# A change to a kernel

A Trainium2 kernel in raw Bass. Each change is traced through the code before it is run; then its result is given, and at the end why.

## The inputs

From the reference program:

~~~python
kernel_name = 'mk_flamingo_gated_d4_seqx_r8_63cf46'
~~~

The reference program's inputs, by name, type and shape:

~~~text
x: float32 [4, 256, 128]
ctx_1024: float32 [4, 1601, 128]
ctxb_2048x8: float32 [4, 1601, 8]
mask_1x1xSxS2_bk1: bool [1, 1, 256, 1601]
g_xattn: float32 [4]
g_ffn: float32 [4]
L0_xattn_Wq: float32 [128, 128]
L0_xattn_bq: float32 [128]
L0_xattn_Wk: float32 [128, 128]
L0_xattn_bk: float32 [128]
L0_xattn_Wv: float32 [128, 128]
L0_xattn_bv: float32 [128]
L0_xattn_Wo: float32 [128, 128]
L0_xattn_bo: float32 [128]
L0_ffn_W_fc: float32 [512, 128]
L0_ffn_ln_w: float32 [512]
L0_ffn_ln_b: float32 [512]
L0_ffn_W_proj: float32 [128, 512]
L1_xattn_q_w: float32 [128, 128]
L1_xattn_q_b: float32 [128]
L1_xattn_k_w: float32 [128, 128]
L1_xattn_k_b: float32 [128]
L1_xattn_v_w: float32 [128, 128]
L1_xattn_v_b: float32 [128]
L1_xattn_kg_w: float32 [128, 128]
L1_xattn_kg_b: float32 [128]
L1_xattn_vg_w: float32 [128, 128]
L1_xattn_vg_b: float32 [128]
L1_xattn_out_w: float32 [128, 128]
L1_xattn_out_b: float32 [128]
L1_xattn_gate: float32 []
L1_ffn_Wr: float32 [128, 8]
L1_ffn_W1: float32 [8, 128, 512]
L1_ffn_b1: float32 [8, 512]
L1_ffn_W2: float32 [8, 512, 128]
L1_ffn_b2: float32 [8, 128]
L2_xattn_wq: float32 [128, 128]
L2_xattn_wk: float32 [128, 128]
L2_xattn_wv: float32 [128, 128]
L2_xattn_wo: float32 [128, 128]
L2_ffn_w_freq_real: float32 [128, 128]
L2_ffn_w_freq_imag: float32 [128, 128]
L2_ffn_bias: float32 [128]
L3_xattn_Wq: float32 [128, 128]
L3_xattn_Wk: float32 [128, 128]
L3_xattn_Wv: float32 [128, 128]
L3_xattn_Wo: float32 [128, 128]
L3_ffn_gate_w: float32 [128, 8]
L3_ffn_gate_b: float32 [8]
L3_ffn_w1: float32 [8, 128, 256]
L3_ffn_b1: float32 [8, 256]
L3_ffn_w2: float32 [8, 256, 128]
L3_ffn_b2: float32 [8, 128]
~~~

## The kernel

This version passes the check below. Parts that the changes do not touch are left out, as marked.

~~~python
from contextlib import ExitStack
import concourse.bass as bass
from concourse import mybir
F32 = mybir.dt.float32
F16 = mybir.dt.float16
U8 = mybir.dt.uint8
ALU = mybir.AluOpType
ACT = mybir.ActivationFunctionType
AX = mybir.AxisListType
P = 128
B, S, D = 4, 256, 128
H, DH = 16, 8
S2 = 1601
TOK = B * S
LAYERS = 4
NT = TOK // P
QT = S // P
HG = 4
UNITS = B * H // HG
PAUSE = 2
PAIRS = HG // 2
R = 32
KQ = 3 * DH
# ... lines 24 to 30 left out
WSCALE = 256.0
FULL = S2 // P
TAIL = S2 - FULL * P
KT = FULL + 1
LKT = S // P
VW = D
E1, HID0, HID1, HID3 = 8, 512, 512, 256
# ... lines 38 to 43 left out
    banks = [f % size for f in range(n)]
# ... lines 45 to 47 left out
class Run:
    def __init__(self, index, layer, nk, mask, before):
        self.index, self.layer, self.nk, self.mask = index, layer, nk, mask
        self.ctx = {0: 0, 2: 1, 3: 2, 4: 3}.get(index)
        self.local = nk == S
        self.turn, self.ahead = (0, 5) if self.local else (3, 7)
# ... lines 54 to 61 left out
        self.banks = ring(2 * self.fills, 3)
# ... lines 63 to 66 left out
        self.fill0 = before.fill0 + UNITS * before.fills if before else 0
        self.step0 = before.step0 + UNITS * before.kt if before else 0
# ... lines 69 to 75 left out
    def rows(self, h):
        return slice(0, P) if self.local else slice(2 * R * h, 2 * R * h + 2 * R)
# ... lines 78 to 88 left out
    def use(self, n, k, first=False):
        return self.use0 + (k - (k > self.turn) if first else n * self.uses - 1 + k)
    def slot(self, par, k, first=False):
        return (k - (k > self.turn) if first else par + 1 + k) % 2
    def pieces(self, first=False):
        return [(k, None if k == self.turn else k - (k > self.turn)) for k in range(self.uses) if not (first and k == self.turn)]
def runs():
    out = []
    for layer, nk, mask in ((0, S2, False), (1, S, False), (1, S2, False), (2, S2, False), (3, S2, True)):
        out.append(Run(len(out), layer, nk, mask, out[-1] if out else None))
# ... lines 99 to 104 stand in the diff
FREE_UP, FREE_HID, FREE_ACC, FREE_W = 4, 3, 8, 4
ROUTE_V = [(3, 12, 0), (15, 24, 12)]
# ... lines 107 to 111 left out
SQ = {n: i for i, (n, _) in enumerate(SQUARE)}
# ... lines 113 to 120 left out
ZCOL = _at
# ... lines 122 to 127 left out
NROW = _at
WQ = ["L0_xattn_Wq", "L1_xattn_q_w", "L2_xattn_wq", "L3_xattn_Wq"]
WO = ["L0_xattn_Wo", "L1_xattn_out_w", "L2_xattn_wo", "L3_xattn_Wo"]
WK = ["L0_xattn_Wk", "L1_xattn_k_w", "L1_xattn_kg_w", "L2_xattn_wk", "L3_xattn_Wk"]
WV = ["L0_xattn_Wv", "L1_xattn_v_w", "L1_xattn_vg_w", "L2_xattn_wv", "L3_xattn_Wv"]
BQ = ["L0_xattn_bq", "L1_xattn_q_b", None, None]
BK = ["L0_xattn_bk", "L1_xattn_k_b", "L1_xattn_kg_b", None, None]
BV = ["L0_xattn_bv", "L1_xattn_v_b", "L1_xattn_vg_b", None, None]
BO = ["L0_xattn_bo", "L1_xattn_out_b", None, None]
def flamingo(nc, a, out):
    ctx = ExitStack()
    with ctx:
        def sb(name, shape, dt=F32):
            return ctx.enter_context(nc.sbuf_tensor(name, shape, dt))
        def sem(name):
            return ctx.enter_context(nc.semaphore(name))
# ... lines 144 to 153 left out
        rows = sb("rows", [1, NROW])
# ... lines 155 to 157 left out
        ctxT = sb("ctxT", [P, 2, S2])
        k1c = sb("k1c", [P, 2, S2 + 1], F16)
        k2c = sb("k2c", [P, 2, S2 + 1], F16)
        v_all = sb("v_all", [P, B, KT, VW])
# ... lines 162 to 166 left out
        q2c = sb("q2c", [P, TOK], F16)
        kp1 = [sb(f"kp1_{i}", [P, S2 + 1], F16) for i in range(2)]
        kp2 = [sb(f"kp2_{i}", [P, KT * P], F16) for i in range(2)]
        qp1 = [sb(f"qp1_{i}", [P, HG, S], F16) for i in range(2)]
        qp2 = [sb(f"qp2_{i}", [P, HG, S], F16) for i in range(2)]
        vg = [sb(f"vg_{i}", [P, KT, HG, R]) for i in range(2)]
        early_mem = [sb(f"early_{i}", [P, 2, HG, S]) for i in range(2)]
# ... lines 174 to 182 left out
        on_loc = sb("on_loc", [P, NT, D])
# ... lines 184 to 191 left out
        lgate = sb("lgate", [P, 3])
# ... lines 193 to 198 left out
        a12 = sb("a12", [P, 2, D])
# ... lines 200 to 227 left out
        maskX = wsq[:, 0:SQ["L3_xattn_Wq"], :].rearrange("p k d -> p (k d)").bitcast(F16)[:, 0:KT * S].rearrange(
            "p (k q) -> p k q", q=S)
        masked = [m.bitcast(F16)[:, 0:2 * (S2 // 4 + 1)].rearrange("p (z n) -> p z n", z=2)
                  for m in (wfcT[:, :], wprT[:, :, :].rearrange("p c d -> p (c d)"))]
# ... lines 232 to 245 stand in the diff
               for part in range(2)] for i in range(2)]
        ws = [[[free16[:, (16 + 4 * i + 2 * k + part) * 512:(17 + 4 * i + 2 * k + part) * 512] for part in range(2)]
# ... lines 248 to 253 stand in the diff
        pa = [ctx.enter_context(nc.psum_tensor(f"score_ring_{i}", [P, 2, 512], F32)) for i in range(2)]
        pe_ = [ctx.enter_context(nc.psum_tensor(f"exp_ring_{i}", [P, 512], F32)) for i in range(3)]
        po = ctx.enter_context(nc.psum_tensor("pv_bank", [P, 512], F32))
        PB = [pa[0][:, 0, :], pa[0][:, 1, :], pa[1][:, 0, :], pa[1][:, 1, :],
              pe_[0][:, :], pe_[1][:, :], pe_[2][:, :], po[:, :]]
        ctxT_d = dram("ctxT_d", [B, P, S2], F32)
        k_d = [dram(f"k_d{r.index}", [UNITS, P, r.nk], F16) for r in RUNS]
# ... lines 261 to 263 left out
        q_units = q_d.rearrange("(u i) n -> u (i n)", i=HG)[:, 0:P * HG * S].rearrange("u (p i q) -> u p i q", p=P, i=HG)
# ... lines 265 to 267 left out
        dconst = sem("dconst")
        padded0, padded, q_zero = sem("padded0"), sem("padded"), sem("q_zero")
        w_turned, w_kept = sem("w_turned"), sem("w_kept")
        prep_v = sem("prep_v")
        prep_a = sem("prep_a")
        prep_p = sem("prep_p")
        ctx_t, ctx_e = sem("ctx_t"), sem("ctx_e")
        prep_w, prep_p0, f_ve, f_rs, r_acc = [sem(n) for n in ("prep_w", "prep_p0", "f_ve", "f_rs", "r_acc")]
        ctx_in, ctx_out, c_ld, k_out, in1, in1x, in2, m_in, e_w = [
# ... lines 277 to 284 stand in the diff
        mask_t, mask_e, prep_m, mask_x = [sem(n) for n in ("mask_t", "mask_e", "prep_m", "mask_x")]
        fill, exped = sem("fill"), sem("exped")
        pv, o_ok, vg_ok = sem("pv"), sem("o_ok"), sem("vg_ok")
        o_t, o_rec, o_inv, o_n, o_add, on_t, on_e, y_ps, y_t, x_ok = [
            sem(n) for n in ("o_t", "o_rec", "o_inv", "o_n", "o_add", "on_t", "on_e", "y_ps", "y_t", "x_ok")]
        f_up, f_act, f_st0, f_st, f_n, f_t, f_ht, f_dn, f_x = [
            sem(n) for n in ("f_up", "f_act", "f_st0", "f_st", "f_n", "f_t", "f_ht", "f_dn", "f_x")]
        r_ps, r_v, r_a, r_ct, r_cc, r_b = [sem(n) for n in ("r_ps", "r_v", "r_a", "r_ct", "r_cc", "r_b")]
        e_up, e_act, e_dn, e_acc, e_b = [sem(n) for n in ("e_up", "e_act", "e_dn", "e_acc", "e_b")]
# ... lines 294 to 297 left out
        sq = lambda name: wsq[:, SQ[name], :]
        col = lambda name, k=0: cols[:, (COL[name] if name else ZCOL) + k:(COL[name] if name else ZCOL) + k + 1]
        row = lambda name, n: spread[:, ROW[name or "zero"]:ROW[name or "zero"] + n]
        def ln_at(layer, ffn):
            return 2 * layer + ffn
        def query_rows(b, part):
            heads = q_d[HG * 4 * b:HG * 4 * b + HG * 4, 0:R * HG * S].rearrange("u (r c) -> u r c", r=R)
            return heads[:, DH * part:DH * part + DH, 0:S]
        @block.sync
        def _(sp):
            sp.dma_start(x[:, :, :], a["x"].rearrange("b (t p) d -> p (b t) d", p=P)).then_inc(ld_x, 16)
            def ctx_load(b):
                if b >= 2:
                    sp.wait_ge(ctx_t, 4 * (b - 1))
                sp.dma_start(ctx_raw[:, b % 2, 0:FULL, :],
                             a["ctx_1024"][b, 0:FULL * P, :].rearrange("(t p) d -> p t d", p=P)
                             ).then_inc(ctx_in[b % 2], 16)
                sp.dma_start(ctx_raw[0:TAIL, b % 2, FULL, :], a["ctx_1024"][b, FULL * P:S2, :]
                             ).then_inc(ctx_in[b % 2], 16)
# ... lines 317 to 344 left out
            def split_rows(dst, b, part):
                v = dst[4 * b:4 * b + 4].rearrange("g (i r) n -> (g i) r n", r=R)
                return v[:, DH * part:DH * part + DH, :]
            def constant_rows(r):
                for b in range(B):
                    sp.dma_start(k_d[r.index][4 * b:4 * b + 4].rearrange("g (i r) n -> (g i) r n", r=R)[:, KQ:R, :],
# ... lines 351 to 399 stand in the diff
                sp.wait_ge(k_1, 4 * (n + 1))
                for part in (0, 2):
# ... lines 402 to 421 stand in the diff
            def loads_start(r):
                pass1(r, 0, 0)
# ... lines 424 to 429 stand in the diff
                    sp.sem_inc(passed_sp, 1)
                    sp.wait_ge(in2[par], IN_DMAS * (r.u0 + n - par + 2))
                    sp.sem_inc(passed_sp, 1)
                    if r.local:
                        sp.dma_start(qp2[par][KQ:KQ + 1, :, :], ms[par][:, :]).then_inc(m_in[par], 16)
                        return
                    for h in range(PAIRS):
                        lo = 2 * R * h + KQ
# ... lines 438 to 458 left out
            def experts(l, which, w_up_d, w_dn_d, hid):
                cc = hid // P
                with sp.Fori(0, E1 // 2) as t:
                    for k in range(2):
                        sp.wait_ge(e_w2, FREE_W - 2 + 2 * (E1 * which + 2 * t + k))
                        sp.dma_start(w_up[k][:, 0:hid], w_up_d[2 * t + k]).then_inc(e_w[k], 16)
# ... lines 465 to 481 stand in the diff
                    experts(l, 1, a["L3_ffn_w1"], a["L3_ffn_w2"], HID3)
            sp.wait_ge(x_ok, 2 * NT * LAYERS)
# ... lines 484 to 486 left out
        def _(pool):
# ... lines 488 to 520 left out
            def expert_bias(which, hid, bcol):
                cc = hid // P
                biases = cols[:, COL[bcol]:COL[bcol] + E1 * cc].rearrange("p (e c) -> p e c", c=cc)
                with pool.Fori(0, E1 // 2) as t:
                    for k in range(2):
# ... lines 526 to 528 left out
                        pool.sem_inc(passed_p, 1)
                        pool.tensor_scalar(wus[k][0][:, 0:hid], w_up[k][:, 0:hid], WSCALE, None, ALU.mult
# ... lines 531 to 536 stand in the diff
                    pool.wait_ge(lv_ok, NT)
                else:
                    pool.wait_ge(v_ok, 4 * B * (r.ctx + 1))
                def copy(b, g, par):
                    src = v[:, b, :, R * g:R * g + R].rearrange("p k (j d) -> p k j d", d=DH)
                    if r.layer == 0:
                        pool.tensor_tensor(vg[par][:, :, :, 0:DH], src,
                                           gate[:, b, :].unsqueeze(2).unsqueeze(3).broadcast_to([P, KT, HG, DH]),
                                           ALU.mult).then_inc(vg_ok, 1)
# ... lines 546 to 551 left out
                for g in range(2, 4):
                    pool.wait_ge(pv, FREE_PT + r.step0 + (g - 1) * r.kt)
                    copy(0, g, g % 2)
                with pool.Fori(1, B) as b:
                    for g in range(4):
                        pool.wait_ge(pv, FREE_PT + r.step0 + (4 * b + g - 1) * r.kt)
                        copy(b, g, g % 2)
# ... lines 559 to 571 stand in the diff
                    for r in RUNS[1:3]:
                        for b in range(B):
                            pool.dma_start(
                                k_d[r.index][4 * b:4 * b + 4].rearrange("g (i r) n -> (g i) r n", r=R)[:, KQ:R, :],
                                one16[:, 0:r.nk]).then_inc(padded, 16)
                    pool.wait_ge(prep_v, 3)
                for r in RUNS:
# ... lines 579 to 587 stand in the diff
                    for m in range(2):
                        half = slice(4 * m, 4 * m + 4)
                        pool.wait_ge(f_st, 4 * (m + 1))
                        pool.tensor_scalar(var_eps[:, half], mv[:, half, 1], LN_EPS, None, ALU.add
# ... lines 592 to 596 left out
        def _(act):
# ... lines 598 to 641 left out
            def ctx_turned(b):
                if b >= 2:
                    act.wait_ge(ctx_out[b % 2], 16 * (b // 2))
                for m in range(4):
                    k = min(4 * P, S2 - m * 4 * P)
                    act.wait_ge(ctx_t, 4 * b + m + 1)
                    act.activation(ctxT[:, b % 2, m * 4 * P:m * 4 * P + k], PB[4 + m][:, 0:k], ACT.Copy
                                   ).then_inc(ctx_e, 1)
            def normT(s):
# ... lines 651 to 656 stand in the diff
                for b in range(B):
                    n = B * g + b
                    if r.layer == 0:
                        if b == 2:
                            weights()
                        if b:
                            ctx_turned(b)
                    if n >= 2:
                        act.wait_ge(k_out[b % 2], 48 * (n // 2))
                    for c in range(4):
                        lo = c * w + min(c, 1)
                        act.wait_ge(k_ps, 4 * n + c + 1)
                        act.activation(k1c[:, b % 2, lo:lo + w + (c == 0)], PB[c][:, 0:w + (c == 0)], ACT.Identity,
                                       bias=col(BK[r.index])).then_inc(k_1, 1)
                    for c in range(0 if BV[r.index] else 4):
                        k = 4 if c < 3 else 1
                        pr = P if c < 3 else TAIL
                        act.wait_ge(v_ps, 4 * n + c + 1)
                        act.activation(v_all[0:pr, b, 4 * c:4 * c + k, :],
                                       PB[4 + c][0:pr, 0:k * VW].rearrange("p (k d) -> p k d", k=k), ACT.Copy
                                       ).then_inc(v_ok, 1)
            def q_split(l):
# ... lines 679 to 685 stand in the diff
                for m in range(2):
                    act.wait_ge(lk_ps, m + 1)
                    act.activation(lk1[:, m * 512:m * 512 + 512], PB[2 + m], ACT.Identity,
                                   bias=col(BK[LOCAL])).then_inc(lk_1, 1)
            def attention(r):
                def evac(n):
                    act.wait_ge(pv, FREE_PT + r.step0 + (n + 1) * r.kt)
                    act.activation(o_all[:, n, :], po[:, 0:S], ACT.Copy).then_inc(o_ok, 1)
# ... lines 694 to 710 left out
                unit(UNITS - 1, 1)
                evac(UNITS - 1)
            def post(l):
                for m in range(2):
# ... lines 715 to 720 stand in the diff
                for m in range(2):
                    for c in range(4):
                        act.wait_ge(f_t, 4 * m + c + 1)
                        act.activation(hT[m][:, c, :], PB[c], ACT.Identity, scale=col("L0_ffn_ln_w", c),
                                       bias=col("L0_ffn_ln_b", c)).then_inc(f_ht, 1)
            def route(which):
                for m in range(2):
# ... lines 728 to 733 stand in the diff
                    act.wait_ge(r_ct, 2 * which + m + 1)
                    act.activation(combT[:, m * 512:m * 512 + 512], PB[2 + m][0:E1, :], ACT.Copy).then_inc(r_cc, 1)
# ... lines 736 to 741 stand in the diff
                        for hf in range(2):
                            act.wait_ge(e_dn, FREE_HID + 2 * E1 * which + 2 * (2 * t + k) + hf - 1)
                            for c in range(cc):
                                act.wait_ge(e_up, up0 + (2 * t + k) * 2 * cc + hf * cc + c + 1)
                                act.activation(hT[hf][:, c, :], PB[(hf * cc + c) % 4], func,
                                               bias=b1_now[k][:, c:c + 1], scale=1.0 / WSCALE)
                                act.activation(hs[hf][0][:, c, :], PB[(hf * cc + c) % 4], func,
                                               bias=b1_now[k][:, c:c + 1], scale=1.0 / WSCALE).then_inc(e_act, 1)
            ctx_turned(0)
            spread_vectors()
            for l in range(LAYERS):
                normT(ln_at(l, 0))
# ... lines 754 to 769 stand in the diff
                if l == 3:
# ... lines 771 to 773 left out
        def _(dve):
            dve.memset(qp2[1][:, :, :], 0.0).then_inc(dconst, 1)
            dve.memset(cols_raw[:, :], 0.0).then_inc(dconst, 1)
            dve.memset(rows[0:1, :], 0.0).then_inc(dconst, 1)
# ... lines 778 to 838 left out
            def k_split(r):
                g = r.ctx
                w = S2 // 4
                for b in range(B):
                    n = B * g + b
                    if r.layer == 0 and b == 2:
                        weights()
                    if n >= 2:
                        dve.wait_ge(k_out[b % 2], 48 * (n // 2))
                    for c in range(4):
                        lo = c * w + min(c, 1)
                        hi = lo + w + (c == 0)
                        dve.wait_ge(k_1, 4 * n + c + 1)
                        dve.scalar_tensor_tensor(out=k2c[:, b % 2, lo:hi], in0=PB[c][:, 0:hi - lo],
                                                 scalar=col(BK[r.index]), in1=k1c[:, b % 2, lo:hi],
                                                 op0=ALU.add, op1=ALU.subtract).then_inc(k_2, 1)
                    for c in range(4 if BV[r.index] else 0):
                        k = 4 if c < 3 else 1
                        pr = P if c < 3 else TAIL
                        dve.wait_ge(v_ps, 4 * n + c + 1)
                        dve.tensor_tensor(v_all[0:pr, b, 4 * c:4 * c + k, :],
                                          PB[4 + c][0:pr, 0:k * VW].rearrange("p (k d) -> p k d", k=k),
                                          row(BV[r.index], D)[0:pr].unsqueeze(1).broadcast_to([pr, k, D]),
                                          ALU.add).then_inc(v_ok, 1)
# ... lines 863 to 888 left out
                def piece(n, par, k, j, first):
                    qt, ((i, c), _) = r.step(j)
                    w = r.chunks[c][1]
                    src = pa[r.slot(par, k, first)][:, :, 0:w]
                    dve.wait_ge(score, r.use(n, k, first) + 1)
                    if r.mask:
                        dve.wait_ge(score_free, r.use(n, k, first) + (k != r.turn + 1))
                        dve.sem_inc(passed, 1)
                        dve.tensor_tensor_reduce(
                            out=masked[j % 2][:, :, 0:w], in0=src,
                            in1=mask_add[:, qt, c:c + 2, 0:w],
                            scale=1.0, scalar=-3.0e38, op0=ALU.add, op1=ALU.max,
                            accum_out=mx[par][:, qt * HG + i, c // 2:c // 2 + 1]).then_inc(score_free, 1)
                    else:
                        dst = mx[par][:, qt * HG:qt * HG + HG, c].rearrange("p (z m) -> p z m", z=2)[:, :, i]
                        dve.tensor_reduce(dst, src, AX.X, ALU.max).then_inc(score_free, 1)
# ... lines 905 to 1078 left out
            def experts_out(which, s, gate_col, then):
                dve.wait_ge(e_acc, 8 + 4 * 2 * E1 * (which + 1))
                for m in range(2):
                    dve.scalar_tensor_tensor(out=x[:, 4 * m:4 * m + 4, :], in0=acc[:, 4 * m:4 * m + 4, :],
                                             scalar=tg[:, gate_col:gate_col + 1], in1=x[:, 4 * m:4 * m + 4, :],
                                             op0=ALU.mult, op1=ALU.add).then_inc(x_ok, 4)
# ... lines 1085 to 1089 left out
            for l in range(LAYERS):
                norm(ln_at(l, 0))
# ... lines 1092 to 1100 stand in the diff
                        heads_out(r)
                residual(n_res, 6, BO[l], l, y_ps, 2 * l, ln_at(l, 1))
                n_res += 1
                after = ln_at(l + 1, 0) if l + 1 < LAYERS else None
# ... lines 1105 to 1117 left out
        def _(pe):
# ... lines 1119 to 1187 left out
            def kv(r):
# ... lines 1189 to 1191 left out
                for b in range(B):
# ... lines 1193 to 1201 left out
                    for c in range(4):
# ... lines 1203 to 1205 left out
                        pe.matmul(PB[c][:, 0:w + (c == 0)], sq(WK[r.index]), ctxT[:, b % 2, lo:lo + w + (c == 0)],
                                  start=True, stop=True).then_inc(k_ps, 1)
                    for c in range(4):
                        if b:
                            pe.wait_ge(v_ok, 4 * (n - 1) + c + 1)
                        for k in range(4 * c, min(4 * c + 4, KT)):
                            pr = P if k < FULL else TAIL
                            ins = pe.matmul(PB[4 + c][0:pr, (k % 4) * VW:(k % 4) * VW + VW],
                                            ctxT[:, b % 2, k * P:k * P + pr], sq(WV[r.index]), start=True, stop=True)
# ... lines 1215 to 1220 stand in the diff
                    pe.matmul(PB[2 + m], sq(WQ[l]), xnT[:, m * 512:m * 512 + 512], start=True, stop=True
                              ).then_inc(q_ps, 1)
            def local_kv():
                pe.wait_ge(q_f, 4)
# ... lines 1225 to 1234 left out
            def attention(r):
# ... lines 1236 to 1241 left out
                def piece(n, par, k, first=False, half=0):
                    use, slot = r.use(n, k, first), r.slot(par, k, first)
                    if k == r.turn:
                        pe.wait_ge(m_ok, r.u0 + n)
                        turn(1 - par, slot, use)
                        return
                    j = k - (k > r.turn)
                    pe.wait_ge(score_free, use + FREE_SCORE - 1)
                    if j == 0:
                        pe.wait_ge(in1[par], IN_DMAS * (r.u0 + n - par + 2))
                        if r.mask:
                            pe.wait_ge(in1x[par], 2 * IN_DMAS * (n - par + 2))
                    qt, banks = r.step(j)
                    w = r.chunks[banks[0][1]][1]
                    if r.mask:
                        pe.sem_inc(passed_pe, 1)
                    for z in (half, 1 - half):
                        i, c = banks[z]
                        at, rows_ = r.chunks[c][0], r.rows(i // 2)
                        q_now, k_now = qp1[par], kp1[par]
                        if r.mask and z:
                            rows_, q_now, k_now = r.rows(1 - i // 2), qpx[par], kpx[par]
                        for t in range(2 if r.mask else 1):
                            q = slice(2 * R * t, 2 * R * t + 2 * R) if r.mask else slice(0, P)
                            ins = pe.matmul(pa[slot][q, z, 0:w],
                                            q_now[rows_, i, qt * P + q.start:qt * P + q.stop],
                                            k_now[rows_, at:at + w], start=True, stop=True)
                    ins.then_inc(score, 1)
# ... lines 1270 to 1309 left out
                def unit(n, par, prev=True, ahead="unit"):
# ... lines 1311 to 1318 left out
                    for s in range(r.kt):
# ... lines 1320 to 1336 left out
                        elif prev:
                            product(n - 1, 1 - par, r.kt + s - r.lag)
                        if ahead is None and s == r.kt // 2:
# ... lines 1340 to 1349 stand in the diff
                    unit(2 * t + 2, 0)
                unit(UNITS - 3, 1)
                unit(UNITS - 2, 0, ahead="rest")
                unit(UNITS - 1, 1, ahead=None)
# ... lines 1354 to 1406 left out
            def ffn2():
                for T in range(NT):
# ... lines 1409 to 1412 left out
                    if T % 4 == 3:
                        ins.then_inc(f_dn, 1)
            def route(which, l):
                for T in range(NT):
                    if T % 4 == 0:
                        pe.wait_ge(ln_xt, 2 * ln_at(l, 1) + T // 4 + 1)
# ... lines 1419 to 1424 stand in the diff
                    if T % 4 == 3:
# ... lines 1426 to 1432 left out
                        ins.then_inc(r_b, 1)
            def experts(which, hid):
# ... lines 1435 to 1440 stand in the diff
                    for c in range(cc):
                        pe.wait_ge(e_act, FREE_UP + act0 + e * 2 * cc + hf * cc + c - 3)
                        for i, (wp, xp) in enumerate(PRODUCTS):
# ... lines 1444 to 1471 left out
            for l in range(LAYERS):
                normT(ln_at(l, 0))
# ... lines 1474 to 1493 stand in the diff
_OUT = (B, S, D)
_NAMES = (["x", "ctx_1024", "ctxb_2048x8", "mask_1x1xSxS2_bk1"] + [n for n, _ in SQUARE] + [n for n, _ in COLS]
          + [n for n, _ in ROWS if n != "zero"]
# ... lines 1497 to 1516 left out
~~~

## The check

Each version is built for the chip and then run in the instruction-level simulator with its race detector on. The run must end, and the outputs must be finite and agree with the reference within bounds. A version can fail by a data race, a semaphore race, a deadlock, NaN or inf, wrong values, a read of memory that it has not written, or a refusal by the build. The simulator fills memory that was never written with NaN and refuses most reads of bytes that still belong to an earlier tile.

## Change 1, to the kernel above

~~~diff
--- before.py
+++ after.py
@@ -99,6 +99,20 @@
     return out
 RUNS = runs()
 LOCAL = 1
+LONG = [r for r in RUNS if not r.local]
+def kv_jobs():
+    keys = [("k", b, c) for b in range(B) for c in range(4)]
+    return keys, [("v", b, c) for b in (2, 3, 0, 1) for c in range(4)]
+KEY_JOBS, VALUE_JOBS = kv_jobs()
+AFTER_PROJECT, AFTER_FFN, AFTER_QUERIES = KEY_JOBS[0:4], KEY_JOBS[4:8], KEY_JOBS[8:16]
+VALUES_FIRST, VALUES_NEXT = 8, 2
+SCRATCH = 8
+def nth_v(g, b, c):
+    return 4 * B * g + (VALUE_JOBS.index(("v", b, c)) if g else 4 * b + c)
+def key_cols(c):
+    w = S2 // 4
+    lo = c * w + min(c, 1)
+    return lo, lo + w + (c == 0)
 IN_DMAS = 16 * 2 // 2
 DIAG = R * HG * S + S
 FREE_SCORE, FREE_EXP, FREE_PT, FREE_PV = 2, 5, 4, 1
@@ -232,14 +246,16 @@
         kpx = [m.bitcast(F16)[:, 0:S2] for m in (v_loc[:, :, :, :].rearrange("p b k d -> p (b k d)"),
                                                  on_loc[:, :, :].rearrange("p t d -> p (t d)"))]
         qpx = [m[:, :].bitcast(F16).rearrange("p (i q) -> p i q", q=S) for m in w_up]
+        scratch = [m[:, i, :, :].rearrange("p b q -> p (b q)")[:, 512 * h:512 * h + S2 // 4 + 1]
+                   for m in early_mem for i in range(2) for h in range(2)]
         ctx_raw = o_all[:, :, :].rearrange("p u q -> p (u q)")[:, 0:2 * KT * D].rearrange(
             "p (b k d) -> p b k d", b=2, d=D)
         mask8 = kp1[1][:, 0:S2].bitcast(U8).rearrange("p (t n) -> p t n", t=QT)
         wfc_raw = kp1[0][:, 0:2 * HID0].bitcast(F32).rearrange("p (c d) -> p c d", d=D)
         wpr_raw = kp2[0][:, 0:2 * HID0].bitcast(F32)
         gate_in = kp2[1][:, 0:2 * B * KT * 8].bitcast(F32).rearrange("p (b k c) -> p b k c", b=B, k=KT)
-        above, tied = [k2c[:, i, 0:2 * NT * E1 * E1].bitcast(F32).rearrange("p (t e j) -> p t e j", t=NT, e=E1)
-                       for i in range(2)]
+        above, tied = [m[:, 0:2 * NT * E1 * E1].bitcast(F32).rearrange("p (t e j) -> p t e j", t=NT, e=E1)
+                       for m in kp2]
         lk1, lk2 = [xn[:, 4 * i:4 * i + 4, :].rearrange("p t d -> p (t d)").bitcast(F16) for i in range(2)]
         free16 = v_all[:, :, :, :].rearrange("p b k d -> p (b k d)").bitcast(F16)
         hs = [[free16[:, (2 * i + part) * 4 * 512:(2 * i + part + 1) * 4 * 512].rearrange("p (c n) -> p c n", c=4)
@@ -248,6 +264,7 @@
                for k in range(2)] for i in range(2)]
         wus, wds = ws
         xs = [q1c, q2c]
+        vb_now = a12[:, 0, :]
         onT = qf
         acc = on
         ytmp = on_loc
@@ -277,8 +294,10 @@
             [sem(f"{n}_{i}") for i in range(2)] for n in ("ctx_in", "ctx_out", "c_ld", "k_out", "in1", "in1x", "in2", "m_in", "e_w")]
         ln_st, ln_mv, ln_ve, ln_rs, ln_xn, ln_t, ln_xt = [
             sem(n) for n in ("ln_st", "ln_mv", "ln_ve", "ln_rs", "ln_xn", "ln_t", "ln_xt")]
-        q_ps, q_f, q_1, q_2, q_out, q_out2 = [sem(n) for n in ("q_ps", "q_f", "q_1", "q_2", "q_out", "q_out2")]
-        k_ps, v_ps, k_1, k_2, v_ok = [sem(n) for n in ("k_ps", "v_ps", "k_1", "k_2", "v_ok")]
+        q_ps, q_f, q_1, q_2, q_b0, q_b0p, q_out, q_out2 = [
+            sem(n) for n in ("q_ps", "q_f", "q_1", "q_2", "q_b0", "q_b0p", "q_out", "q_out2")]
+        k_ps, v_ps, k_1, k_f, k_2, v_ok, vb_row, vb_add = [
+            sem(n) for n in ("k_ps", "v_ps", "k_1", "k_f", "k_2", "v_ok", "vb_row", "vb_add")]
         lk_ps, lk_1, lk_2, lk_out, lv_ok = [sem(n) for n in ("lk_ps", "lk_1", "lk_2", "lk_out", "lv_ok")]
         score, score_free = sem("score"), sem("score_free")
         mx_done, m_ok = sem("mx_done"), sem("m_ok")
@@ -351,49 +370,54 @@
                                  one16[:, 0:r.nk]).then_inc(padded0, 16)
             def k_prep(r):
                 g = r.ctx
-                if r.layer == 0:
-                    sp.wait_ge(dconst, 5)
-                    constant_rows(r)
-                    ctx_load(2)
-                else:
+                sp.wait_ge(dconst, 5)
+                constant_rows(r)
+                ctx_load(2)
+                q_store(0)
+                for b in range(B):
+                    sp.wait_ge(ctx_e, 4 * b + 4)
+                    sp.dma_start(ctxT_d[b], ctxT[:, b % 2, :]).then_inc(ctx_out[b % 2], 16)
+                    if b == 0:
+                        ctx_load(3)
+                    k_store(r, g, b)
+                    if b == 1:
+                        sp.wait_ge(q_out, 16 * 12)
+                        sp.wait_ge(padded0, 16 * B)
+                        sp.wait_ge(dconst, 9)
+                        sp.wait_ge(prep_w, 10)
+                        sp.wait_ge(prep_v, 10)
+                        sp.wait_ge(prep_m, QT)
+                        sp.wait_ge(k_out[0], 48 * (B // 2 * g + 1))
+                        loads_start(r)
+            def keys_early(r):
+                g = r.ctx
+                if g == 1:
                     for i in range(2):
                         sp.wait_ge(ctx_out[i], 16 * B // 2)
-                    c_load(r, g, 0)
-                    c_load(r, g, 1)
-                q_store(r.layer)
+                for b in range(2):
+                    sp.wait_ge(k_ps, 4 * B * g)
+                    sp.wait_ge(v_ps, 4 * B * g)
+                    c_load(b)
+                for b in range(2):
+                    sp.wait_ge(k_ps, 4 * (B * g + b + 1))
+                    c_load(b + 2)
+                    k_store(r, g, b)
+            def keys_late(r):
+                g = r.ctx
+                for b in range(2):
+                    sp.wait_ge(k_ps, 4 * (B * g + b + 3))
+                    sp.wait_ge(v_ps, nth_v(g, b + 2, 3) + 1)
+                    c_load(b)
+            def queries_out(r):
+                q_store(r.layer, (0,), q_b0)
                 if r.mask:
                     for i in range(2):
                         sp.dma_start(maskX[2 * R * i:2 * R * i + 2 * R, :, :],
                                      maskT[2 * R * (1 - i):2 * R * (1 - i) + 2 * R, :, :]).then_inc(mask_x, 16)
-                for b in range(B):
-                    if r.layer == 0:
-                        sp.wait_ge(ctx_e, 4 * b + 4)
-                        sp.dma_start(ctxT_d[b], ctxT[:, b % 2, :]).then_inc(ctx_out[b % 2], 16)
-                        if b == 0:
-                            ctx_load(3)
-                    elif b + 2 < B:
-                        c_load(r, g, b + 2)
-                    k_store(r, g, b)
-                    if b == 1:
-                        sp.wait_ge(q_out, 16 * (12 + 8 * r.layer))
-                        if r.layer:
-                            sp.wait_ge(q_out2, 16 * 4 * r.layer)
-                        if r.layer == 0:
-                            sp.wait_ge(padded0, 16 * B)
-                            sp.wait_ge(dconst, 9)
-                            sp.wait_ge(prep_w, 10)
-                            sp.wait_ge(prep_v, 10)
-                            sp.wait_ge(prep_m, QT)
-                        if r.layer == 1:
-                            sp.wait_ge(padded, 16 * B * 2)
-                            sp.wait_ge(lk_out, 16 * 12)
-                        else:
-                            sp.wait_ge(k_out[0], 48 * (B // 2 * g + 1))
-                        loads_start(RUNS[LOCAL] if r.layer == 1 else r)
-            def c_load(r, g, b):
-                n = B * g + b
-                sp.wait_ge(k_ps, 4 * (n - 1))
-                sp.wait_ge(v_ps, 4 * (n - 1))
+            def all_queries(l):
+                sp.wait_ge(q_out, 16 * (12 + 6 * l))
+                sp.wait_ge(q_out2, 16 * 3 * l)
+            def c_load(b):
                 sp.dma_start(ctxT[:, b % 2, :], ctxT_d[b]).then_inc(c_ld[b % 2], 16)
             def k_store(r, g, b):
                 n = B * g + b
@@ -402,20 +426,26 @@
                     sp.dma_start(split_rows(k_d[r.index], b, part), k1c[:, b % 2, 0:S2]).then_inc(k_out[b % 2], 16)
                 sp.wait_ge(k_2, 4 * (n + 1))
                 sp.dma_start(split_rows(k_d[r.index], b, 1), k2c[:, b % 2, 0:S2]).then_inc(k_out[b % 2], 16)
-            def q_store(l):
+            def q_store(l, batches=range(B), out_sem=q_out):
                 sp.wait_ge(q_2, 2 * (l + 1))
                 if l == 0:
                     sp.wait_ge(q_zero, 16)
-                for b in range(B):
+                for b in batches:
                     for part, src in ((0, q1c), (1, q1c), (2, q2c))[:2 if l else 3]:
-                        sp.dma_start(query_rows(b, part), src[:, b * S:b * S + S]).then_inc(q_out, 16)
-            def pass1(r, n, par):
-                sp.dma_start(kp1[par][:, 0:r.nk], k_d[r.index][n]).then_inc(in1[par], 16)
-                sp.dma_start(qp1[par][:, :, :], q_units[n]).then_inc(in1[par], 16)
-                if r.mask:
-                    for h in range(PAIRS):
-                        sp.dma_start(kpx[par][r.rows(1 - h), :], k_d[r.index][n, r.rows(h), :]).then_inc(in1x[par], 16)
-                        sp.dma_start(qpx[par][r.rows(1 - h), :, :], q_units[n, r.rows(h)]).then_inc(in1x[par], 16)
+                        sp.dma_start(query_rows(b, part), src[:, b * S:b * S + S]).then_inc(out_sem, 16)
+            def pass1(r, n, par, keys=True, queries=True):
+                if keys:
+                    sp.dma_start(kp1[par][:, 0:r.nk], k_d[r.index][n]).then_inc(in1[par], 16)
+                    if r.mask:
+                        for h in range(PAIRS):
+                            sp.dma_start(kpx[par][r.rows(1 - h), :], k_d[r.index][n, r.rows(h), :]
+                                         ).then_inc(in1x[par], 16)
+                if queries:
+                    sp.dma_start(qp1[par][:, :, :], q_units[n]).then_inc(in1[par], 16)
+                    if r.mask:
+                        for h in range(PAIRS):
+                            sp.dma_start(qpx[par][r.rows(1 - h), :, :], q_units[n, r.rows(h)]
+                                         ).then_inc(in1x[par], 16)
             def pass2(r, n, par):
                 sp.dma_start(kp2[par][:, 0:r.nk], k_d[r.index][n]).then_inc(in2[par], 16)
                 sp.dma_start(qp2[par][:, :, :], q_units[n]).then_inc(in2[par], 16)
@@ -424,6 +454,15 @@
                 pass1(r, 1, 1)
                 if r.u0:
                     sp.wait_ge(fill, r.fill0)
+                pass2(r, 0, 0)
+            def loads_after_queries(r):
+                sp.wait_ge(k_out[0], 48 * (B // 2 * r.ctx + 1))
+                pass1(r, 0, 0, queries=False)
+                sp.wait_ge(q_b0, 32 * r.layer)
+                sp.wait_ge(q_b0p, 16 * r.layer)
+                pass1(r, 0, 0, keys=False)
+                pass1(r, 1, 1)
+                sp.wait_ge(fill, r.fill0)
                 pass2(r, 0, 0)
             def loads(r):
                 def maxima(n, par):
@@ -465,17 +504,34 @@
                         sp.dma_start(w_dn[k][:, 0:cc, :],
                                      w_dn_d[2 * t + k].rearrange("(c p) d -> p c d", p=P)).then_inc(e_w[k], 16)
             for l in range(LAYERS):
-                for r in RUNS:
-                    if r.layer == l and not r.local:
-                        k_prep(r)
-                for r in RUNS:
-                    if r.layer == l:
-                        if not r.local:
-                            for i in range(2):
-                                sp.wait_ge(k_out[i], 48 * (B // 2) * (r.ctx + 1))
-                            if r.layer == 1:
-                                loads_start(r)
-                        loads(r)
+                r = LONG[l]
+                if l == 0:
+                    k_prep(r)
+                else:
+                    queries_out(r)
+                    if l > 1:
+                        loads_after_queries(r)
+                    q_store(l, range(1, B))
+                    for b in range(2, B):
+                        k_store(r, r.ctx, b)
+                    if l == 1:
+                        sp.wait_ge(q_b0, 32)
+                        sp.wait_ge(q_b0p, 16)
+                        all_queries(l)
+                        sp.wait_ge(padded, 16 * B * 2)
+                        sp.wait_ge(lk_out, 16 * 12)
+                        loads_start(RUNS[LOCAL])
+                        loads(RUNS[LOCAL])
+                for i in range(2):
+                    sp.wait_ge(k_out[i], 48 * (B // 2) * (r.ctx + 1))
+                if l == 1:
+                    loads_start(r)
+                if l:
+                    keys_late(r)
+                    all_queries(l)
+                loads(r)
+                if l + 1 < LAYERS:
+                    keys_early(LONG[l + 1])
                 if l == 1:
                     experts(l, 0, a["L1_ffn_W1"], a["L1_ffn_W2"], HID1)
                 if l == 3:
@@ -531,6 +587,17 @@
                                            ).then_inc(e_w1, 1)
                         pool.tensor_scalar(wds[k][0][:, 0:hid], w_dn[k][:, 0:cc, :].rearrange("p c d -> p (c d)"),
                                            WSCALE, None, ALU.mult).then_inc(e_w1, 1)
+            def key_seconds(r, jobs):
+                g = r.ctx
+                for job in jobs:
+                    _, b, c = job
+                    n, m, (lo, hi) = B * g + b, KEY_JOBS.index(job), key_cols(c)
+                    if c == 0:
+                        pool.wait_ge(k_out[b % 2], 48 * (n // 2))
+                    pool.wait_ge(k_1, 4 * n + c + 1)
+                    pool.wait_ge(k_f, len(KEY_JOBS) * (g - 1) + m + 1)
+                    pool.tensor_tensor(k2c[:, b % 2, lo:hi], scratch[m % SCRATCH][:, 0:hi - lo], k1c[:, b % 2, lo:hi],
+                                       ALU.subtract).then_inc(k_2, 1)
             def unit_v(r):
                 v = v_loc if r.local else v_all
                 if r.local:
@@ -559,13 +626,16 @@
             for l in range(LAYERS):
                 norm(ln_at(l, 0))
                 if l:
+                    key_seconds(LONG[l], AFTER_FFN)
                     pool.wait_ge(q_2, 2 * (l + 1))
                     for b in range(B):
                         pool.dma_start(
                             query_rows(b, 2),
-                            q2c[:, b * S:b * S + S]).then_inc(q_out2, 16)
+                            q2c[:, b * S:b * S + S]).then_inc(q_out2 if b else q_b0p, 16)
                 if l == 1:
                     local_store()
+                if l:
+                    key_seconds(LONG[l], AFTER_QUERIES)
                 if l == 0:
                     weights([w for w in enumerate(SQUARE) if w[1][1]])
                     pool.wait_ge(dconst, 5)
@@ -579,9 +649,17 @@
                     if r.layer == l:
                         unit_v(r)
                 if l == 1:
+                    pool.wait_ge(o_n, NT * 2)
+                    pool.tensor_scalar(vb_now, row(BV[2], D), lgate[:, 2:3], None, ALU.mult).then_inc(vb_row, 1)
+                    pool.wait_ge(vb_row, 1)
+                    pool.tensor_tensor(on_loc[:, :, :], on_loc[:, :, :], vb_now.unsqueeze(1).broadcast_to([P, NT, D]),
+                                       ALU.add).then_inc(vb_add, 1)
+                    pool.wait_ge(vb_add, 1)
                     pool.wait_ge(o_n, NT * 3)
                     pool.tensor_tensor(on[:, :, :], on[:, :, :], on_loc[:, :, :], ALU.add).then_inc(o_add, 1)
                 norm(ln_at(l, 1))
+                if l + 1 < LAYERS:
+                    key_seconds(LONG[l + 1], AFTER_PROJECT)
                 if l in (1, 3):
                     expert_bias(l // 2, HID1 if l == 1 else HID3, "L1_ffn_b1" if l == 1 else "L3_ffn_b1")
                 if l == 0:
@@ -651,6 +729,29 @@
                 for m in range(2):
                     act.wait_ge(ln_t, 2 * s + m + 1)
                     act.activation(xnT[:, m * 512:m * 512 + 512], PB[m], ACT.Copy).then_inc(ln_xt, 1)
+            def key_firsts(r, jobs, banks):
+                g = r.ctx
+                for at, job in enumerate(jobs):
+                    _, b, c = job
+                    n, m, (lo, hi), bank = B * g + b, KEY_JOBS.index(job), key_cols(c), PB[banks[at % 4]]
+                    if c == 0:
+                        act.wait_ge(k_out[b % 2], 48 * (n // 2))
+                    if m >= SCRATCH:
+                        act.wait_ge(k_2, 4 * B * g + m - SCRATCH + 1)
+                    act.wait_ge(k_ps, 4 * n + c + 1)
+                    act.activation(k1c[:, b % 2, lo:hi], bank[:, 0:hi - lo], ACT.Identity, bias=col(BK[r.index])
+                                   ).then_inc(k_1, 1)
+                    act.activation(scratch[m % SCRATCH][:, 0:hi - lo], bank[:, 0:hi - lo], ACT.Identity,
+                                   bias=col(BK[r.index])).then_inc(k_f, 1)
+            def values(r):
+                g = r.ctx
+                for at, (_, b, c) in enumerate(VALUE_JOBS):
+                    k = 4 if c < 3 else 1
+                    pr = P if c < 3 else TAIL
+                    act.wait_ge(v_ps, nth_v(g, b, c) + 1)
+                    act.activation(v_all[0:pr, b, 4 * c:4 * c + k, :],
+                                   PB[4 + at % 4][0:pr, 0:k * VW].rearrange("p (k d) -> p k d", k=k), ACT.Copy
+                                   ).then_inc(v_ok, 1)
             def k_split(r):
                 g = r.ctx
                 w = S2 // 4
@@ -679,7 +780,8 @@
                 for m in range(2):
                     act.wait_ge(q_f, 2 * l + m + 1)
                     if l:
-                        act.wait_ge(q_out, 16 * (12 + 8 * (l - 1)))
+                        act.wait_ge(q_out, 16 * (12 + 6 * (l - 1)))
+                        act.wait_ge(q_b0, 32 * (l - 1))
                     act.activation(q1c[:, m * 512:m * 512 + 512], qf[:, m * 512:m * 512 + 512], ACT.Copy
                                    ).then_inc(q_1, 1)
             def local_split():
@@ -715,6 +817,7 @@
                     act.wait_ge(on_t, 2 * l + m + 1)
                     act.activation(onT[:, m * 512:m * 512 + 512], PB[4 + m], ACT.Copy).then_inc(on_e, 1)
             def ffn0():
+                act.wait_ge(k_2, 4 * (B + 1))
                 for T in range(NT):
                     act.wait_ge(f_up, T + 1)
                     act.activation(h0[:, T, :], PB[2 + T % 4], ACT.Gelu).then_inc(f_act, 1)
@@ -728,6 +831,8 @@
                     sl = slice(m * 512, m * 512 + 512)
                     act.wait_ge(ln_xt, 2 * ln_at(2 * which + 1, 1) + m + 1)
                     act.activation(xs[0][:, sl], xnT[:, sl], ACT.Copy).then_inc(x_1, 1)
+                if which == 0:
+                    key_firsts(LONG[2], AFTER_FFN, (4, 5, 0, 1))
                 act.wait_ge(r_v, ROUTE_V[which][0])
                 act.activation(lex[:, :, :], lsh[:, :, :], ACT.Exp).then_inc(r_a, 1)
                 for m in range(2):
@@ -736,6 +841,8 @@
             def experts(which, hid, func):
                 cc = hid // P
                 up0 = which and 2 * E1 * (HID1 // P)
+                if which == 0:
+                    act.wait_ge(k_2, 4 * (2 * B + 2))
                 with act.Fori(0, E1 // 2) as t:
                     for k in range(2):
                         act.wait_ge(e_b, E1 * which + 2 * t + k + 1)
@@ -754,16 +861,27 @@
                 q_split(l)
                 if l == 1:
                     local_split()
-                for r in RUNS:
-                    if r.layer == l and not r.local:
-                        k_split(r)
+                if l == 0:
+                    k_split(LONG[0])
+                else:
+                    key_firsts(LONG[l], AFTER_QUERIES, (4, 5, 6, 7))
                 for r in RUNS:
                     if r.layer == l:
+                        if r.ctx:
+                            values(r)
+                        act.wait_ge(k_2, 4 * B * (l + 1))
                         attention(r)
                 post(l)
+                if l + 1 < LAYERS:
+                    act.wait_ge(pv, FREE_PT + LONG[l].step0 + UNITS * KT)
+                    key_firsts(LONG[l + 1], AFTER_PROJECT, (2, 3, 4, 5))
                 normT(ln_at(l, 1))
                 if l == 0:
                     ffn0()
+                if l in (0, 2):
+                    if l == 0:
+                        act.wait_ge(f_dn, 2)
+                    key_firsts(LONG[l + 1], AFTER_FFN, (2, 3, 4, 5))
                 if l == 1:
                     route(0)
                     experts(0, HID1, ACT.Gelu)
@@ -1092,9 +1210,8 @@
                 q_split(l)
                 if l == 1:
                     local_split()
-                for r in RUNS:
-                    if r.layer == l and not r.local:
-                        k_split(r)
+                if l == 0:
+                    k_split(LONG[0])
                 for r in RUNS:
                     if r.layer == l:
                         attention(r)
@@ -1215,6 +1332,31 @@
                         ins.then_inc(v_ps, 1)
                 pe.wait_ge(k_2, 4 * B * (g + 1))
                 pe.wait_ge(v_ok, 4 * B * (g + 1))
+            def keys_now(r, jobs, banks):
+                g = r.ctx
+                for at, job in enumerate(jobs):
+                    _, b, c = job
+                    n, (lo, hi) = B * g + b, key_cols(c)
+                    if c == 0:
+                        pe.wait_ge(c_ld[b % 2], 16 * (3 * (g - 1) + 1 + b // 2))
+                    if at >= 4:
+                        pe.wait_ge(k_f, len(KEY_JOBS) * (g - 1) + KEY_JOBS.index(job) - 3)
+                    pe.matmul(PB[banks[at % 4]][:, 0:hi - lo], sq(WK[r.index]), ctxT[:, b % 2, lo:hi],
+                              start=True, stop=True).then_inc(k_ps, 1)
+            def keys_kept(r, jobs):
+                pe.wait_ge(k_f, len(KEY_JOBS) * (r.ctx - 1) + KEY_JOBS.index(jobs[-1]) + 1)
+            def value_job(r, at):
+                g = r.ctx
+                _, b, c = VALUE_JOBS[at]
+                if c == 0:
+                    pe.wait_ge(c_ld[b % 2], 16 * (3 * (g - 1) + (2 if b >= 2 else 3)))
+                if at >= 4:
+                    pe.wait_ge(v_ok, 4 * B * g + at - 3)
+                for k in range(4 * c, min(4 * c + 4, KT)):
+                    pr = P if k < FULL else TAIL
+                    ins = pe.matmul(PB[4 + at % 4][0:pr, (k % 4) * VW:(k % 4) * VW + VW],
+                                    ctxT[:, b % 2, k * P:k * P + pr], sq(WV[r.index]), start=True, stop=True)
+                ins.then_inc(v_ps, 1)
             def queries(l):
                 for m in range(2):
                     pe.wait_ge(ln_xt, 2 * ln_at(l, 0) + m + 1)
@@ -1340,10 +1482,17 @@
                             heads_out(r, range(0, NT // 2))
                 if r.mask:
                     pe.wait_ge(mask_x, 32)
-                for k, _ in r.pieces(first=True):
-                    piece(0, 0, k, first=True)
-                for k in range(r.ahead):
-                    piece(1, 1, k)
+                given = 0
+                starts = [(0, k, True) for k, _ in r.pieces(first=True)] + [(1, k, False) for k in range(r.ahead)]
+                for at, (n, k, first) in enumerate(starts):
+                    if r.ctx and at % VALUES_NEXT == 0:
+                        upto = min(len(VALUE_JOBS), VALUES_FIRST + at)
+                        for i in range(given, upto):
+                            value_job(r, i)
+                        given = upto
+                    piece(n, n, k, first=first)
+                if r.ctx:
+                    pe.wait_ge(v_ok, 4 * B * (r.ctx + 1))
                 unit(0, 0, prev=False)
                 with pe.Fori(0, UNITS // 2 - 2) as t:
                     unit(2 * t + 1, 1)
@@ -1419,6 +1568,8 @@
                     ins = pe.matmul(PB[2][:, T * E1:T * E1 + E1], xnT[:, T * P:T * P + P], wr[:, which, :],
                                     start=True, stop=True)
                 ins.then_inc(r_ps, 1)
+                if which == 0:
+                    keys_now(LONG[2], AFTER_FFN, (4, 5, 0, 1))
                 pe.wait_ge(r_v, ROUTE_V[which][1])
                 for T in range(NT):
                     ins = pe.transpose(PB[2 + T // 4][0:E1, (T % 4) * P:(T % 4) * P + P], comb[:, T, :], ident[:, :])
@@ -1435,6 +1586,8 @@
                 cc = hid // P
                 act0 = which and 2 * E1 * (HID1 // P)
                 pe.wait_ge(x_2, 2 * which + 2)
+                if which == 0:
+                    keys_kept(LONG[2], AFTER_FFN)
                 def up(e, k, hf):
                     if hf == 0:
                         pe.wait_ge(e_w2, FREE_W + 2 * (E1 * which + e) + 2)
@@ -1474,20 +1627,30 @@
                 queries(l)
                 if l == 1:
                     local_kv()
-                for r in RUNS:
-                    if r.layer == l and not r.local:
-                        kv(r)
+                if l == 0:
+                    kv(LONG[0])
+                else:
+                    pe.wait_ge(q_f, 2 * (l + 1))
+                    keys_now(LONG[l], AFTER_QUERIES, (4, 5, 6, 7))
+                    keys_kept(LONG[l], AFTER_QUERIES)
                 for r in RUNS:
                     if r.layer == l:
                         attention(r)
                         heads_out(r, range(NT // 2, NT))
                         pe.wait_ge(o_n, NT * r.index + NT)
                 project(l)
+                if l + 1 < LAYERS:
+                    keys_now(LONG[l + 1], AFTER_PROJECT, (2, 3, 4, 5))
                 normT(ln_at(l, 1))
+                if l + 1 < LAYERS:
+                    keys_kept(LONG[l + 1], AFTER_PROJECT)
                 if l == 0:
                     ffn0()
                 if l == 2:
                     ffn2()
+                if l in (0, 2):
+                    keys_now(LONG[l + 1], AFTER_FFN, (2, 3, 4, 5))
+                    keys_kept(LONG[l + 1], AFTER_FFN)
                 if l in (1, 3):
                     route(l // 2, l)
                     experts(l // 2, HID1 if l == 1 else HID3)
~~~

### Trace

1. Hunks in order.
 - Constants: LONG, KEY_JOBS (index m = 4b+c), VALUE_JOBS (batches 2, 3, 0, 1), `nth_v`, `key_cols`.
 - Views: `scratch` over early_mem, `above`/`tied` moved from k2c to kp2, `vb_now` over a12.
 - Semaphores: q_b0, q_b0p, k_f, vb_row, vb_add.
 - SP: `k_prep` is for layer 0 only; new `keys_early`, `keys_late`, `queries_out`, `loads_after_queries`; the layer loop is rewritten.
 - Pool: `key_seconds` with three call sites; the gated value bias is added to on_loc.
 - ACT: `key_firsts`, `values`, waits on k_2 in `ffn0`, `experts` and before attention.
 - DVE: `k_split` only for LONG[0].
 - PE: `keys_now`, `keys_kept`, `value_job`, and their calls in route, experts, attention and the layer loop.

2. Scratch shapes. early_mem is two tensors [P, 2, HG, S], so one half is 4*256 = 1024 floats. Slices start at 0 or 512 and run 401 columns, to 913 at most. `key_cols` gives 401 columns for c=0 (0 to 401) and 400 for the others (c=3: 1201 to 1601). All fit, and eight slots serve m % 8.

3. Do the context loads count correctly? In each later layer, c_ld[0] gets batch 0, batch 2 (`keys_early`) and batch 0 again (`keys_late`), so 3*16. `keys_now` waits for 16*(3*(g-1)+1+b//2): g=1, b=0 gives 16, b=2 gives 32. `value_job` uses +2 for batches 2 and 3 and +3 for batches 0 and 1. The counts agree, and each overwrite of ctxT follows a k_ps or v_ps wait.

4. Query counters. Layer 0 puts 12 DMAs on q_out; each later layer puts 3 batches * 2 = 6, plus 2 on q_b0. `all_queries(1)` waits for 16*18 = 288, and q_out2 for 48 from Pool's batches 1 to 3. Both are reachable, and q_b0p takes Pool's batch 0.

5. Values in attention. `if r.ctx` is false for ctx 0 and for the local run (None). For LONG[1], jobs 0 to 7 go out before the first piece, and at=8 raises `upto` to 16. With r.ahead = 7 pieces after the first-pass ones, this point is reached provided r.uses is large enough; its line is left out. ACT's `values` drains in the same order, and job 4 waits v_ok 17. `keys_late` waits nth_v(1,2,3)+1 = 20, reached by job 3. Batch 0 needs no later work, so this part moves.

6. Who increments k_2 now? DVE's `k_split(LONG[0])` gives 16. From then on only Pool's `key_seconds` does so. That function is new, so no left-out unchanged line can call it. Its calls in Pool's program order, up to the first at l=2, are as follows.
 - l=0, after norm(ln_at(0,1)): LONG[1] AFTER_PROJECT, k_2 = 20.
 - l=1, after norm(ln_at(1,0)): LONG[1] AFTER_FFN, 24; then AFTER_QUERIES, 32.
 - l=1, after norm(ln_at(1,1)): LONG[2] AFTER_PROJECT, 36.
 - l=1, next: `expert_bias(0, ...)`.
 - l=2, after norm(ln_at(2,0)): LONG[2] AFTER_FFN, 40.

7. Layer 0's waits against that list. `ffn0` waits k_2 >= 4*(B+1) = 20, which the first call supplies before Pool turns to f_st. SP's `keys_early(LONG[1])` then wants 24 for batch 1's `k_store`, supplied at the head of layer 1. Between them lie `ffn0` and the norm; layer 0 has no expert loads queued on SP behind `keys_early`. Layer 0 closes.

8. Layer 1, AFTER_QUERIES. ACT's m=15 waits k_2 >= 16+15-8+1 = 24, which Pool has already given. Batch 2 waits k_out[0] >= 144, from `keys_early`'s batch 0 store. Batch 3's key_firsts waits k_out[1] >= 144, from the batch 1 store. These too are met.

9. Can layer 1's experts begin? ACT has `if which == 0: act.wait_ge(k_2, 4 * (2 * B + 2))`, which is 40. By step 6, Pool's 40 comes after `expert_bias(0, ...)` and after norm(ln_at(2,0)). ACT therefore stands before its expert loop with k_2 at 36. PE and ACT have done their part of LONG[2] AFTER_FFN inside `route`, so k_1 and k_f are ready; only Pool's subtraction is missing.

10. Could Pool pass `expert_bias` on its own? It scales `w_up[k]` and `w_dn[k]`, loaded by SP's `experts(l, 0, ...)`. SP runs `keys_early(LONG[2])` first, and its b=1 `k_store(r, g, 1)` has n = 9 and `sp.wait_ge(k_2, 4 * (n + 1))`, again 40. So SP never issues the expert weights. Pool's e_w wait falls in lines left out, but the loop refills two buffers for eight experts.

11. Even were Pool to get past those buffers, its next norm normalises x after layer 1's experts. DVE's `experts_out` waits e_acc >= 8 + 64, which follows ACT's e_act, behind the blocked k_2 wait. The cycle is ACT and SP waiting for Pool's k_2 = 40, Pool waiting for SP's weights and the expert output. No interleaving breaks it, since each engine's printed order fixes it.

12. Remaining places. Layer 3 has `which` = 1, so its experts carry no k_2 wait, and layer 2 has no experts. The bias sum on on_loc waits o_n, vb_row and vb_add in turn, and reads lie in SBUF. Whether a12 or early_mem is still in use elsewhere at those times rests on lines left out; nothing printed shows a race there.

13. Weighing: the missing AFTER_FFN subtraction before Pool's layer 1 `expert_bias` is certain on every schedule, and nothing printed before it fails. The forecast is a deadlock in layer 1 at the start of the first expert block, with ACT and SP held at k_2 >= 40 while k_2 stays at 36.

Verdict before the run: it deadlocks (chance of passing: 4 in 100).

### Result

The version deadlocked.

~~~text
DeadlockException: Deadlock detected!
simulate(): machine quiescent with 11 timeline(s) still parked — deadlock:
  Core 0: PL waits for SP, SP waits for PL.
  The program has branches, so an instruction said to be still to come may never run.
  Core 0: PL is stuck at I-1561 (EventSemaphore, just before kernel.py:586): e_w_0 (Sem142) is 0 and must be >= 32. SP I-665 (DMACopy, kernel.py:503) would add 16, but comes 5 instructions after I-648, where SP is stuck; 3 more instructions would add to it.
  Core 0: SP is stuck at I-648 (DMACopy, kernel.py:428): k_2 (Sem163) is 36 and must be >= 40. PL I-1595 (TensorTensor, kernel.py:599) would add 1, but comes 16 instructions after I-1561, where PL is stuck; 27 more instructions would add to it.
  Core 0: PE is stuck at I-10692 (EventSemaphore, just before kernel.py:1597): e_w2 (Sem218) is 4 and must be >= 6. DVE I-5587 (TensorScalarPtr, kernel.py:1165) would add 1, but DVE is stuck at it; 15 more instructions would add to it.
  Core 0: ACT is stuck at I-3251 (RegisterMove, just after kernel.py:840): k_2 (
~~~

## Trying a fix

Steps 6, 9 and 10 found it: SP I-648 and ACT I-3251 need `k_2` 40 while it is 36, and Pool is parked in `expert_bias` on `e_w_0`. `LONG[2]`'s `AFTER_FFN` subtraction must move, not be repeated, to before `expert_bias`; layers 1 and 3 keep their head calls.

~~~diff
--- before.py
+++ after.py
@@ -626,6 +626,7 @@
             for l in range(LAYERS):
                 norm(ln_at(l, 0))
+                if l in (1, 3):
+                    key_seconds(LONG[l], AFTER_FFN)
                 if l:
-                    key_seconds(LONG[l], AFTER_FFN)
                     pool.wait_ge(q_2, 2 * (l + 1))
                     for b in range(B):
@@ -661,4 +662,6 @@
                 if l + 1 < LAYERS:
                     key_seconds(LONG[l + 1], AFTER_PROJECT)
+                if l == 1:
+                    key_seconds(LONG[2], AFTER_FFN)
                 if l in (1, 3):
                     expert_bias(l // 2, HID1 if l == 1 else HID3, "L1_ffn_b1" if l == 1 else "L3_ffn_b1")
~~~

Pool's moved jobs need `k_out[1]` at 192, already complete, and `k_1` and `k_f`, which ACT raises in `route` before its expert wait. `k_2` then reaches 40, freeing SP and ACT, and every job still runs once. Layer 3's first expert block has no `k_2` wait. The risk is a hidden race over `early_mem` or a PSUM bank in left-out lines behind the stuck waits, in layer 1's experts or later, since the run never reached them; passing remains the likelier outcome. Chance of passing: 66 in 100.

The patched version passed the check.

The run confirms that `k_2` reaches 40 before Pool scales expert weights, and that the remaining program ends with agreeing outputs; the patched version was not run on a chip. The patch cures the fault and keeps the early key jobs. Pool now does the four subtractions before its first scaling, which could not have started ahead of them, because SP's expert loads stand behind the same count. The two hunks were not tested apart.

## Why change 1 failed

The deciding rule comes from the code: an engine runs its stream in order, so the increment that frees a wait must not stand behind that wait, either in the same stream or through a chain of waits in other engines' streams. Before the change, DVE raised the count in `k_split` inside the same layer, before attention and the experts. A chip would hang too (not run): the Trainium skill's page "Debugging Trainium Hangs" lists unsatisfiable semaphore waits as a cause.

The trace in hindsight. The forecast was right, and steps 6, 9 and 10 decided it. One sentence of step 5 is wrong: batch 0 does have later work, since value jobs 8 to 11 compute its values and wait for the reload by `keys_late`; the part moves all the same. Step 10 left Pool's wait open because its line is left out, and the result settles it. Step 5 rested on a left-out `r.uses`; the run got through layer 1's attention. Step 12 left `a12` and `early_mem` open; the deadlock does not settle `early_mem`, though the patched version, which keeps those uses, passed the check.

To carry over. When work that raises a counting semaphore moves, or a wait on the count is added or moved, list the raising engine's calls in program order against every wait on the count. Check that no call that a wait needs stands behind something that the waiting engine does only after that wait, directly or through other engines.
